# A change to a kernel

A Trainium2 kernel in raw Bass. Each change is traced through the code before it is run; then its result is given, and at the end why.

## The inputs

From the reference program:

~~~python
kernel_name = 'mk_dlrm_tower_d1_rec_r8_107fd1'
~~~

The reference program's inputs, by name, type and shape:

~~~text
dense_ctx: float32 [2048, 16]
ids: int32 [2048, 39]
tbl_0: float32 [125000, 64]
tbl_1: float32 [1250, 64]
tbl_2: float32 [1000, 64]
tbl_3: float32 [1000, 64]
tbl_4: float32 [1000, 64]
tbl_5: float32 [1000, 64]
tbl_6: float32 [1250, 64]
tbl_7: float32 [1250, 64]
tbl_8: float32 [1250, 64]
tbl_9: float32 [1000, 64]
tbl_10: float32 [1000, 64]
tbl_11: float32 [1250, 64]
tbl_12: float32 [1000, 64]
tbl_13: float32 [125000, 64]
tbl_14: float32 [12500, 64]
tbl_15: float32 [1250, 64]
tbl_16: float32 [1250, 64]
tbl_17: float32 [12500, 64]
tbl_18: float32 [125000, 64]
tbl_19: float32 [1000, 64]
tbl_20: float32 [1250, 64]
tbl_21: float32 [1000, 64]
tbl_22: float32 [12500, 64]
tbl_23: float32 [12500, 64]
tbl_24: float32 [1250, 64]
tbl_25: float32 [1250, 64]
tbl_26: float32 [1000, 64]
tbl_27: float32 [1250, 64]
tbl_28: float32 [1250, 64]
tbl_29: float32 [1250, 64]
tbl_30: float32 [1250, 64]
tbl_31: float32 [1250, 64]
tbl_32: float32 [12500, 64]
tbl_33: float32 [1250, 64]
tbl_34: float32 [1000, 64]
tbl_35: float32 [1250, 64]
tbl_36: float32 [1000, 64]
tbl_37: float32 [12500, 64]
tbl_38: float32 [12500, 64]
W_top1: float32 [144, 512]
b_top1: float32 [512]
W_top2: float32 [512, 256]
b_top2: float32 [256]
W_top3: float32 [256, 1]
L0_rec_inner_w: float32 [128, 39]
~~~

## The kernel

This version passes the check below.

~~~python
from contextlib import ExitStack
import concourse.bass as bass
import numpy as np
from concourse import mybir
F32 = mybir.dt.float32
BF16 = mybir.dt.bfloat16
F16 = mybir.dt.float16
F32R = mybir.dt.float32r
I32 = mybir.dt.int32
ALU = mybir.AluOpType
ACT = mybir.ActivationFunctionType
AX = mybir.AxisListType
P = 128
B, F, E, U = 2048, 39, 64, 128
D, H1, H2 = 16, 512, 256
TB = 128
NB = 2 * TB
STEPS = B // NB
KP = 125
PAIR_CH = [8] * 6 + [10]
PAIRS = len(PAIR_CH)
N_ONEHOT = 2 * PAIRS
MAX_CH = max(PAIR_CH)
PARTS = 3
J = 3
EG = 22
PITCH = J * EG
KT = J * F
UNITS = EG // 2
ORDER = [(g // 2, g % 2, j) for g in range(EG) for j in range(J) if g + EG * j < E]
QUADS = len(ORDER) // 4
FIRST_OF_UNIT = [min(n for n, o in enumerate(ORDER) if o[0] == u) for u in range(UNITS)] + [E]
XR = 4
SQ = 3
OHR = 3
STAGES = 4
HALVES = (slice(0, 4), slice(4, N_ONEHOT))
JOBS = [
    ("look", (0, 0), -0.9), ("look", (0, 1), -0.8), ("mlp", 0, 3), ("look", (1, 0), 3.5),
    ("look", (1, 1), 4.5), ("mlp", 1, 6.5), ("look", (2, 0), 7), ("look", (2, 1), 7),
    ("mlp", 2, 9.5), ("look", (3, 0), 10), ("look", (3, 1), 10.5), ("mlp", 3, 11.5),
    ("look", (4, 0), 12), ("look", (4, 1), 12.5), ("look", (5, 0), 13.5), ("look", (5, 1), 13.5),
    ("look", (6, 0), 15.5), ("look", (6, 1), 17),
]
assert len(JOBS) % 2 == 0
START = -4
TURN_AT = [-1.2, -1.2] + [2 * u - 4.3 for u in range(2, UNITS)]
TURN_LAG = 0.2
HIGH_LAG = -0.1
LOW_LAG = 0.5
QUAD_AT = [2 * ORDER[4 * q + 3][0] + ORDER[4 * q + 3][1] for q in range(QUADS)]
SQUARE_LAG = 0.1
ADD_LAG = 0.6
JOB_LAG = 0.4
FILL_LAG = 0.6
READ_LAG = -0.2
HOT_LEAD = 2.7
HOT_AT = [at - HOT_LEAD for kind, what, at in JOBS if kind == "look" and what[1] == 0]
CAST_AT = max(HOT_AT) + 1
def mlp_jobs(s):
    for n, (kind, part, at) in enumerate(JOBS):
        if kind == "mlp":
            yield n, max(at, EG - 0.6) if part >= 2 and isinstance(s, int) and s == STEPS - 1 else at
def last_in_ring(n, ring, slot):
    return max(m for m in range(n) if m % ring == slot)
def timetable(rows, s):
    steps = [(at + k * EG, k, name, n) for k in (-1, 0, 1) for at, name, n in rows(s + k)
             if START <= at + k * EG < START + EG]
    return [step[1:] for step in sorted(steps, key=lambda step: step[0])]
LOOKS = 2 * PAIRS
MLP_READS = [2, 4, 6, 7]
MLPS = MLP_READS[-1]
def build(nc, tables, ids, ids_by_field, dense_t, w_t, w1, b1, w2, b2, w3, out):
    with ExitStack() as ctx:
        def sb(name, shape, dt):
            return ctx.enter_context(nc.sbuf_tensor(name, shape, dt))
        def pb(name, shape, dt):
            return ctx.enter_context(nc.psum_tensor(name, shape, dt))
        def sem(name):
            return ctx.enter_context(nc.semaphore(name))
        x_all = sb("x_all", [P, 4, F * PITCH], F32)
        x = [x_all[:, k, :] for k in range(4)]
        x_slots = [t.rearrange("p (f c) -> p f c", c=PITCH) for t in x]
        stage = [x_all[0:KP, 2:4, :].rearrange("p k c -> p (k c)")[:, k * 2 * MAX_CH * E:][:, 0:2 * ch * E]
                 .rearrange("p (q c e) -> p q c e", q=2, c=ch)
                 for k, ch in [(n % STAGES, ch) for n, ch in enumerate(PAIR_CH)]]
        idx = [sb(f"idx{k}", [P, F], I32) for k in range(4)]
        idb = sb("idb", [KP, N_ONEHOT, NB], I32)
        idh = sb("idh", [KP, N_ONEHOT, NB], F16)
        onehot = [sb(f"onehot{k}", [KP, MAX_CH, 2, NB], BF16) for k in range(OHR)]
        table = [sb(f"table{k}", [KP, 2, ch, PARTS, E], BF16) for k, ch in enumerate(PAIR_CH)]
        row_no = {ch: sb(f"row_no{ch}", [KP, ch], F32) for ch in sorted(set(PAIR_CH))}
        xh = sb("xh", [KT, XR, 2, NB], F32R)
        xl = sb("xl", [KT, XR, 2, NB], F32R)
        wj = [sb(f"wj{j}", [KT, U], F32) for j in range(J)]
        wjh = [sb(f"wjh{j}", [KT, U], F32R) for j in range(J)]
        wjl = [sb(f"wjl{j}", [KT, U], F32R) for j in range(J)]
        ident = sb("ident", [P, P], F32)
        ones = sb("ones", [P, P], F32)
        sq = [sb(f"sq{k}", [P, 4 * NB], F32) for k in range(SQ)]
        acc_all = sb("acc_all", [P, 2, 4 * NB], F32)
        acc = [acc_all[:, k, :] for k in range(2)]
        z = [sb(f"z{k}", [P, NB], F32) for k in range(2)]
        dense = sb("dense", [P, B], F32R)
        dense_f = acc_all[0:D, :, :].rearrange("p k c -> p (k c)")
        y = [sb(f"y{k}", [1, NB], F32) for k in range(2)]
        w1z = sb("w1z", [P, H1], F32)
        w1d = sb("w1d", [P, H1], F32R)
        w2s = sb("w2s", [P, H1 // P, H2], F32)
        w3s = sb("w3s", [P, H2 // P], F32)
        b1s = sb("b1s", [P, H1 // P], F32)
        b2s = sb("b2s", [P, H2 // P], F32)
        h1 = sb("h1", [P, H1 // P, NB], F32)
        w1d_f = h1[0:D, 0:2, :].rearrange("p k c -> p (k c)")
        h2 = sb("h2", [P, H2 // P, NB], F32)
        delta = [pb(f"delta{k}", [P, 4 * NB], F32) for k in range(2)]
        turned = [pb(f"turned{k}", [P, 2, 2, TB], F32) for k in range(2)]
        side = [pb(f"side{k}", [P, 512], F32) for k in range(2)]
        idx_in = [sem(f"idx_in{k}") for k in range(4)]
        gathered = [sem(f"gathered{k}") for k in range(4)]
        idb_in = [sem(f"idb_in{half}") for half in range(2)]
        tables_in = [sem(f"tables_in{k}") for k in range(PAIRS)]
        wj_in = sem("wj_in")
        mlp_in = sem("mlp_in")
        rest_in = sem("rest_in")
        stored = [sem(f"stored{k}") for k in range(2)]
        pads_zero = sem("pads_zero")
        ones_set = sem("ones_set")
        wj_zero = sem("wj_zero")
        dense_zero = sem("dense_zero")
        ident_set = sem("ident_set")
        rows_set = sem("rows_set")
        part1 = sem("part1")
        rest1 = sem("rest1")
        part2 = sem("part2")
        split = sem("split")
        cast = sem("cast")
        hot = sem("hot")
        looked = sem("looked")
        filled = sem("filled")
        turned_up = sem("turned_up")
        xh_ready = sem("xh_ready")
        xl_ready = sem("xl_ready")
        dense_high = sem("dense_high")
        dense_low = sem("dense_low")
        wj_high = sem("wj_high")
        wj_low = sem("wj_low")
        projected = sem("projected")
        squared = sem("squared")
        summed = sem("summed")
        z_ready = sem("z_ready")
        mlp_done = sem("mlp_done")
        mlp_read = sem("mlp_read")
        out_row = out.rearrange("b o -> o b")
        at_units = lambda s: s * UNITS
        at_quads = lambda s: s * QUADS
        at_sums = lambda s: s * (QUADS - 1)
        at_looks = lambda s: (s + 1) * LOOKS
        at_pairs = lambda s: (s + 1) * PAIRS
        at_mlps = lambda s: (s - 1) * 4
        at_reads = lambda s: (s - 1) * MLPS
        def in_range(s, first=0, last=STEPS - 1):
            return not isinstance(s, int) or first <= s <= last
        def wait(eng, semaphore, value):
            if not isinstance(value, int) or value > 0:
                eng.wait_ge(semaphore, value)
        def supersteps(eng, step, first, last):
            assert (last - first) % 2 == 1
            with eng.Fori(0, (last - first + 1) // 2) as i:
                for k in range(2):
                    step(i * 2 + (first + k), (first + k) % 2)
        with nc.Block() as block:
            @block.sync
            def _(sp):
                def load_idx(s, k):
                    sp.dma_start(idx[k][:, :], ids[bass.ds((s * 2 + k % 2) * TB, TB), :]).then_inc(idx_in[k], 16)
                def load_idb(s):
                    for half, fields in enumerate(HALVES):
                        src = ids_by_field[fields, bass.ds(s * NB, NB)]
                        sp.dma_start(idb[:, fields, :], src.partition_broadcast(KP)).then_inc(idb_in[half], 16)
                load_idx(0, 0)
                load_idx(0, 1)
                load_idb(0)
                for k, ch in enumerate(PAIR_CH):
                    if k >= STAGES:
                        sp.wait_ge(split, k - STAGES + 1)
                    for q in range(2):
                        sp.dma_start(stage[k][:, q, :, :], tables[2 * k + q].rearrange("(p c) e -> p c e", c=ch)).then_inc(tables_in[k], 16)
                    if k == STAGES - 1:
                        sp.dma_start(dense_f[:, :], dense_t).then_inc(mlp_in, 16)
                        sp.dma_start(w1d_f[:, :], w1[P:P + D, :]).then_inc(mlp_in, 16)
                        sp.wait_ge(wj_zero, J)
                        for j in range(J):
                            sp.dma_start(wj[j][j:KT:J, :], w_t).then_inc(wj_in, 16)
                load_idx(1, 2)
                load_idx(1, 3)
                sp.wait_ge(cast, 2)
                load_idb(1)
                sp.dma_start(w1z[:, :], w1[0:P, :]).then_inc(rest_in, 16)
                sp.dma_start(w2s[:, :, :], w2.rearrange("(k p) n -> p k n", p=P)).then_inc(rest_in, 16)
                with nc.allow_non_contiguous_dma(reason="small vectors, once"):
                    sp.dma_start(w3s[:, :], w3.rearrange("(k p) o -> p (k o)", p=P)).then_inc(rest_in, 16)
                    sp.dma_start(b1s[:, :], b1.rearrange("(k p) -> p k", p=P)).then_inc(stored[0], 16)
                    sp.dma_start(b2s[:, :], b2.rearrange("(k p) -> p k", p=P)).then_inc(stored[1], 16)
                def step(s, p):
                    for k in (2 * p, 2 * p + 1):
                        sp.wait_ge(gathered[k], (s - p) * (8 * (F - N_ONEHOT)))
                        load_idx(s, k)
                    sp.wait_ge(cast, s * 2)
                    load_idb(s)
                supersteps(sp, step, 2, STEPS - 1)
                sp.wait_ge(cast, STEPS * 2)
                load_idb(STEPS - 1)
                for k in range(2):
                    sp.wait_ge(stored[k], 16 + 16 * (STEPS // 2))
            @block.gpsimd
            def _(pool):
                def gather(s, p, first=False):
                    if not first:
                        pool.wait_ge(turned_up, at_units(s - 1))
                    for k in (2 * p, 2 * p + 1):
                        pool.wait_ge(idx_in[k], 16 if first else s * 8 + (16 - 8 * p))
                        if not first:
                            pool.nop(nofuse=True)
                        for f in range(N_ONEHOT, F):
                            pool.indirect_dma_start(
                                x_slots[k][:, f, 0:E], None, tables[f],
                                bass.IndirectOffsetOnAxis(idx[k][:, f:f + 1], 0),
                            ).then_inc(gathered[k], 16)
                for ch, rows in row_no.items():
                    pool.iota(rows[:, :], [[1, ch]], base=0, channel_multiplier=ch,
                              allow_small_or_imprecise_dtypes=True).then_inc(rows_set, 1)
                pool.wait_ge(ones_set, 1)
                pool.affine_select(ident[:, :], ones[:, :], [[-1, P]], ALU.is_equal, 0.0,
                                   base=0, channel_multiplier=1).then_inc(ident_set, 1)
                gather(0, 0, first=True)
                pool.wait_ge(split, PAIRS)
                gather(1, 1, first=True)
                supersteps(pool, gather, 2, STEPS - 1)
            @block.tensor
            def _(pe):
                def free_bank(s, n):
                    known = isinstance(s, int)
                    for back in range(3):
                        for m in reversed(range(n if back == 0 else len(JOBS))):
                            kind, what = JOBS[m][:2]
                            there = not known or (s - back >= 1 if kind == "mlp" else -1 <= s - back < STEPS - 1)
                            if m % 2 == n % 2 and there:
                                if kind == "look":
                                    pe.wait_ge(filled, at_looks(s - back) + 2 * what[0] + what[1] + 1)
                                else:
                                    pe.wait_ge(mlp_read, at_reads(s - back) + MLP_READS[what])
                                return
                def look_up(s, n, k, h):
                    free_bank(s, n)
                    if h == 0:
                        pe.wait_ge(hot, at_pairs(s) + k + 1)
                    if isinstance(s, int) and s == -1 and h == 0:
                        pe.wait_ge(split, k + 1)
                    for q in range(2):
                        for c in range(PAIR_CH[k]):
                            mm = pe.matmul(side[n % 2][:, q * PARTS * E:(q + 1) * PARTS * E],
                                           onehot[k % OHR][:, c, q, h * TB:(h + 1) * TB],
                                           table[k][:, q, c, :, :].rearrange("p r e -> p (r e)"),
                                           start=c == 0, stop=c == PAIR_CH[k] - 1)
                    mm.then_inc(looked, 1)
                def mlp(s, n, part, p):
                    if part == 0:
                        pe.wait_ge(z_ready, s)
                    free_bank(s, n)
                    bank = side[n % 2]
                    if part < 2:
                        for m in range(2):
                            cols = slice((2 * part + m) * P, (2 * part + m + 1) * P)
                            o = bank[:, m * NB:(m + 1) * NB]
                            pe.matmul(o, w1z[:, cols], z[1 - p][:, :], start=True, stop=False)
                            mm = pe.matmul(o, w1d[:, cols], dense[:, bass.ds((s - 1) * NB, NB)],
                                           start=False, stop=True)
                    elif part == 2:
                        for m in range(2):
                            for k in range(H1 // P):
                                if m == 0:
                                    pe.wait_ge(mlp_read, at_reads(s) + k + 1)
                                mm = pe.matmul(bank[:, m * NB:(m + 1) * NB], w2s[:, k, m * P:(m + 1) * P],
                                               h1[:, k, :], start=k == 0, stop=k == H1 // P - 1)
                    else:
                        for k in range(H2 // P):
                            pe.wait_ge(mlp_read, at_reads(s) + MLP_READS[1] + k + 1)
                            mm = pe.matmul(bank[0:1, 0:NB], w3s[:, k:k + 1], h2[:, k, :],
                                           start=k == 0, stop=k == H2 // P - 1)
                    mm.then_inc(mlp_done, 1)
                def transpose(s, u, p):
                    if u == 0:
                        for k in (2 * p, 2 * p + 1):
                            pe.wait_ge(gathered[k], (s - p + 2) * (8 * (F - N_ONEHOT)))
                        pe.wait_ge(filled, at_looks(s))
                    wait(pe, xl_ready, at_units(s) + (u - 1 if u >= 2 else 0))
                    for g in range(2):
                        for h in range(2):
                            e0 = 2 * u + g
                            mm = pe.transpose(turned[u % 2][0:KT, g, h, :], x[2 * p + h][:, e0:e0 + EG * (KT - 1) + 1:EG],
                                              ident[:, :])
                    mm.then_inc(turned_up, 1)
                def project(s, group):
                    u, g = group // 2, group % 2
                    if g == 0:
                        pe.wait_ge(xl_ready, at_units(s) + u + 1)
                    for n in range(len(ORDER)):
                        if ORDER[n][:2] != (u, g):
                            continue
                        j = ORDER[n][2]
                        quad = n // 4
                        if n % 4 == 0:
                            wait(pe, squared, at_quads(s) + quad - 1)
                        o = delta[quad % 2][:, (n % 4) * NB:(n % 4 + 1) * NB]
                        pe.matmul(o, wjh[j][:, :], xh[:, u % XR, g, :], start=True, stop=False)
                        pe.matmul(o, wjh[j][:, :], xl[:, u % XR, g, :], start=False, stop=False)
                        mm = pe.matmul(o, wjl[j][:, :], xh[:, u % XR, g, :], start=False, stop=True)
                        if n % 4 == 3:
                            mm.then_inc(projected, 1)
                def rows(s):
                    todo = []
                    if in_range(s):
                        todo += [(TURN_AT[u] + TURN_LAG, "transpose", u) for u in range(UNITS)]
                        todo += [(g, "project", g) for g in range(EG)]
                    if in_range(s, last=STEPS - 2):
                        todo += [(at + JOB_LAG, "look up", n) for n, (kind, _, at) in enumerate(JOBS) if kind == "look"]
                    if in_range(s, first=1, last=STEPS):
                        todo += [(at + JOB_LAG, "mlp", n) for n, at in mlp_jobs(s)]
                    return todo
                def step(s, p):
                    for k, name, n in timetable(rows, s):
                        if name == "transpose":
                            transpose(s + k, n, (p + k) % 2)
                        elif name == "project":
                            project(s + k, n)
                        elif name == "look up":
                            look_up(s + k, n, *JOBS[n][1])
                        else:
                            mlp(s + k, n, JOBS[n][1], (p + k) % 2)
                pe.wait_ge(ident_set, 1)
                for n, (kind, what, _) in enumerate(JOBS):
                    if kind == "look":
                        look_up(-1, n, *what)
                pe.wait_ge(pads_zero, 2)
                pe.wait_ge(wj_low, J)
                step(-1, 1)
                step(0, 0)
                pe.wait_ge(pads_zero, 4)
                pe.wait_ge(dense_low, 4)
                pe.wait_ge(rest_in, 16 * 3)
                supersteps(pe, step, 1, STEPS - 2)
                step(STEPS - 1, 1)
                step(STEPS, 0)
            @block.scalar
            def _(act):
                def cast_ids(s, half):
                    fields = HALVES[half]
                    act.wait_ge(idb_in[half], s * 16 + 16)
                    if half == 0:
                        wait(act, hot, at_pairs(s - 1))
                    act.activation(idh[:, fields, :], idb[:, fields, :], ACT.Copy).then_inc(cast, 1)
                def free_xr(s, u):
                    last = u - XR if u >= XR else last_in_ring(UNITS, XR, u % XR)
                    wait(act, projected, at_quads(s if u >= XR else s - 1) + (FIRST_OF_UNIT[last + 1] - 1) // 4 + 1)
                def high_half(s, u):
                    act.wait_ge(turned_up, at_units(s) + u + 1)
                    free_xr(s, u)
                    act.activation(xh[:, u % XR, :, :], turned[u % 2][0:KT, :, :, :].rearrange("p g h b -> p g (h b)"),
                                   ACT.Copy).then_inc(xh_ready, 1)
                def square(s, quad, p):
                    act.wait_ge(projected, at_quads(s) + quad + 1)
                    if quad == 0:
                        to = acc[p]
                    else:
                        wait(act, summed, at_sums(s) + quad - 1 - (SQ - 1))
                        to = sq[(quad - 1) % SQ]
                    act.activation(to[:, :], delta[quad % 2][:, :], ACT.Square).then_inc(squared, 1)
                def read_mlp(s, n, part, p):
                    act.wait_ge(mlp_done, at_mlps(s) + part + 1)
                    bank = side[n % 2]
                    if part < 3:
                        to, bias = ((h1, b1s), (h1, b1s), (h2, b2s))[part]
                        for m in range(2):
                            k = 2 * part + m if part < 2 else m
                            act.activation(to[:, k, :], bank[:, m * NB:(m + 1) * NB], ACT.Relu,
                                           bias=bias[:, k:k + 1]).then_inc(mlp_read, 1)
                    else:
                        act.wait_ge(stored[1 - p], s * 8 + 8 * p)
                        act.activation(y[1 - p][:, :], bank[0:1, 0:NB], ACT.Copy).then_inc(mlp_read, 1)
                        act.wait_ge(mlp_read, at_reads(s) + MLPS)
                        act.dma_start(out_row[:, bass.ds((s - 1) * NB, NB)], y[1 - p][:, :]).then_inc(stored[1 - p], 16)
                def rows(s):
                    todo = []
                    if in_range(s):
                        todo += [(TURN_AT[u] + HIGH_LAG, "high half", u) for u in range(UNITS)]
                        todo += [(QUAD_AT[q] + SQUARE_LAG, "square", q) for q in range(QUADS)]
                    if in_range(s, first=1, last=STEPS):
                        todo += [(at + JOB_LAG + READ_LAG, "read mlp", n) for n, at in mlp_jobs(s)]
                    if in_range(s, last=STEPS - 2):
                        todo += [(CAST_AT + 0.1 * half, "cast ids", half) for half in range(2)]
                    return todo
                def step(s, p):
                    for k, name, n in timetable(rows, s):
                        if name == "high half":
                            high_half(s + k, n)
                        elif name == "square":
                            square(s + k, n, (p + k) % 2)
                        elif name == "read mlp":
                            read_mlp(s + k, n, JOBS[n][1], (p + k) % 2)
                        else:
                            cast_ids(s + k + 2, n)
                cast_ids(0, 0)
                cast_ids(0, 1)
                for k in range(PAIRS + 1):
                    if k < PAIRS:
                        act.wait_ge(tables_in[k], 32)
                        act.activation(table[k][:, :, :, 0, :], stage[k], ACT.Copy).then_inc(part1, 1)
                    if k:
                        act.wait_ge(rest1, k)
                        act.activation(table[k - 1][:, :, :, 1, :], stage[k - 1], ACT.Copy).then_inc(part2, 1)
                    if k == STAGES - 1:
                        act.wait_ge(wj_in, 16 * J)
                        for j in range(J):
                            act.activation(wjh[j][:, :], wj[j][:, :], ACT.Copy).then_inc(wj_high, 1)
                        act.wait_ge(mlp_in, 32)
                        act.wait_ge(dense_zero, 2)
                        act.activation(dense[0:D, :], dense_f[:, :], ACT.Copy).then_inc(dense_high, 1)
                        act.activation(dense[64:64 + D, :], dense_f[:, :], ACT.Copy).then_inc(dense_high, 1)
                        act.activation(w1d[0:D, :], w1d_f[:, :], ACT.Copy).then_inc(dense_high, 1)
                        act.activation(w1d[32:32 + D, :], w1d_f[:, :], ACT.Copy).then_inc(dense_high, 1)
                act.wait_ge(dense_low, 2)
                act.activation(dense[96:96 + D, :], dense[32:32 + D, :].bitcast(F32), ACT.Copy).then_inc(dense_low, 1)
                act.activation(w1d[96:96 + D, :], w1d[64:64 + D, :].bitcast(F32), ACT.Copy).then_inc(dense_low, 1)
                cast_ids(1, 0)
                cast_ids(1, 1)
                step(-1, 1)
                step(0, 0)
                for k in range(2):
                    act.wait_ge(stored[k], 16)
                supersteps(act, step, 1, STEPS - 2)
                step(STEPS - 1, 1)
                step(STEPS, 0)
            @block.vector
            def _(dve):
                def make_hot(s, k):
                    dve.wait_ge(cast, (s + 1) * 2 + (1 if 2 * k + 2 <= HALVES[0].stop else 2))
                    if k >= OHR:
                        dve.wait_ge(looked, at_looks(s) + 2 * (k - OHR) + 2)
                    elif not (isinstance(s, int) and s == -1):
                        dve.wait_ge(looked, at_looks(s - 1) + 2 * last_in_ring(PAIRS, OHR, k) + 2)
                    ch = PAIR_CH[k]
                    for c in range(ch):
                        ins = dve.tensor_scalar(onehot[k % OHR][:, c, :, :], idh[:, 2 * k:2 * k + 2, :],
                                                row_no[ch][:, c:c + 1], None, ALU.is_equal)
                    ins.then_inc(hot, 1)
                def low_half(s, u):
                    dve.wait_ge(xh_ready, at_units(s) + u + 1)
                    dve.tensor_tensor(xl[:, u % XR, :, :], turned[u % 2][0:KT, :, :, :].rearrange("p g h b -> p g (h b)"),
                                      xh[:, u % XR, :, :].bitcast(F32), ALU.subtract).then_inc(xl_ready, 1)
                def fill(s, n, k, h, p):
                    dve.wait_ge(looked, at_looks(s) + 2 * k + h + 1)
                    parts = side[n % 2][:, 0:2 * PARTS * E].rearrange("p (q r e) -> p q e r", q=2, r=PARTS)
                    dve.tensor_reduce(x_slots[2 * p + h][:, 2 * k:2 * k + 2, 0:E], parts, AX.X, ALU.add).then_inc(filled, 1)
                def add(s, quad, p):
                    if quad == 0:
                        return
                    dve.wait_ge(squared, at_quads(s) + quad + 1)
                    if quad > 1:
                        dve.wait_ge(summed, at_sums(s) + quad - 1)
                    dve.tensor_tensor(acc[p][:, :], acc[p][:, :], sq[(quad - 1) % SQ][:, :], ALU.add).then_inc(summed, 1)
                    if quad == QUADS - 1:
                        dve.wait_ge(summed, at_sums(s) + quad)
                        dve.tensor_reduce(z[p][:, :], acc[p][:, :].rearrange("p (e b) -> p b e", e=4), AX.X,
                                          ALU.add).then_inc(z_ready, 1)
                def rows(s):
                    todo = []
                    if in_range(s):
                        todo += [(TURN_AT[u] + LOW_LAG, "low half", u) for u in range(UNITS)]
                        todo += [(QUAD_AT[q] + ADD_LAG, "add", q) for q in range(QUADS)]
                    if in_range(s, last=STEPS - 2):
                        todo += [(at + FILL_LAG, "fill", n) for n, (kind, _, at) in enumerate(JOBS) if kind == "look"]
                        todo += [(HOT_AT[k], "make hot", k) for k in range(PAIRS)]
                    return todo
                def step(s, p):
                    for k, name, n in timetable(rows, s):
                        if name == "low half":
                            low_half(s + k, n)
                        elif name == "add":
                            add(s + k, n, (p + k) % 2)
                        elif name == "fill":
                            fill(s + k, n, *JOBS[n][1], (p + k + 1) % 2)
                        else:
                            make_hot(s + k, n)
                dve.memset(ones[:, :], 1.0).then_inc(ones_set, 1)
                for j in range(J):
                    dve.memset(wj[j][:, :], 0.0).then_inc(wj_zero, 1)
                for t in x_slots[0:2]:
                    dve.memset(t[:, :, E:PITCH], 0.0).then_inc(pads_zero, 1)
                dve.memset(w1d[:, :].bitcast(F32), 0.0).then_inc(dense_zero, 1)
                dve.memset(dense[:, :].bitcast(F32), 0.0).then_inc(dense_zero, 1)
                dve.wait_ge(rows_set, len(row_no))
                make_hot(-1, 0)
                make_hot(-1, 1)
                def fill_first(pair):
                    for n, (kind, what, _) in enumerate(JOBS):
                        if kind == "look" and what[0] == pair:
                            fill(-1, n, *what, 0)
                for k in range(PAIRS + 1):
                    if k < PAIRS:
                        dve.wait_ge(part1, k + 1)
                        dve.tensor_tensor(stage[k], stage[k], table[k][:, :, :, 0, :], ALU.subtract).then_inc(rest1, 1)
                    if k:
                        dve.wait_ge(part2, k)
                        dve.tensor_tensor(table[k - 1][:, :, :, 2, :], stage[k - 1], table[k - 1][:, :, :, 1, :],
                                          ALU.subtract).then_inc(split, 1)
                    if k == PAIRS - 2:
                        dve.wait_ge(wj_high, J)
                        for j in range(J):
                            dve.tensor_tensor(wjl[j][:, :], wj[j][:, :], wjh[j][:, :].bitcast(F32), ALU.subtract).then_inc(wj_low, 1)
                        dve.wait_ge(dense_high, 4)
                        dve.tensor_tensor(dense[32:32 + D, :], dense_f[:, :], dense[0:D, :].bitcast(F32), ALU.subtract).then_inc(dense_low, 1)
                        dve.tensor_tensor(w1d[64:64 + D, :], w1d_f[:, :], w1d[0:D, :].bitcast(F32), ALU.subtract).then_inc(dense_low, 1)
                    if k >= 2:
                        fill_first(k - 2)
                        if k < PAIRS:
                            make_hot(-1, k)
                fill_first(PAIRS - 1)
                dve.wait_ge(split, PAIRS)
                for t in x_slots[2:4]:
                    dve.memset(t[:, :, E:PITCH], 0.0).then_inc(pads_zero, 1)
                step(-1, 1)
                step(0, 0)
                supersteps(dve, step, 1, STEPS - 2)
                step(STEPS - 1, 1)
                step(STEPS, 0)
def kernel(**inputs):
    import concourse.bacc as bacc
    from concourse.bass_utils import run_bass_kernel_spmd as run
    nc = bacc.Bacc("TRN2", target_bir_lowering=False, num_devices=1)
    arrays = {}
    def put(name, a):
        a = np.ascontiguousarray(a)
        arrays[name] = a
        return nc.dram_tensor(name, a.shape, mybir.dt.from_np(a.dtype), kind="ExternalInput").ap()
    small = []
    for ch in PAIR_CH:
        small += [f for f in range(F) if inputs[f"tbl_{f}"].shape[0] == KP * ch and f not in small][:2]
    slots = small + [f for f in range(F) if f not in small]
    ids = np.asarray(inputs["ids"])
    tables = [put(f"tbl_{f}", inputs[f"tbl_{f}"]) for f in slots]
    args = [
        put("ids", ids[:, slots]),
        put("ids_by_field", ids[:, small].T),
        put("dense_t", np.asarray(inputs["dense_ctx"]).T),
        put("w_t", np.asarray(inputs["L0_rec_inner_w"])[:, slots].T),
    ]
    args += [put(n, inputs[n]) for n in ("W_top1", "b_top1", "W_top2", "b_top2", "W_top3")]
    out = nc.dram_tensor("out", (B, 1), F32, kind="ExternalOutput").ap()
    build(nc, tables, *args, out)
    r = run(nc, [arrays], core_ids=[0])
    return r.results[0]["out"]
~~~

## The check

Each version is built for the chip and then run in the instruction-level simulator with its race detector on. The run must end, and the outputs must be finite and agree with the reference within bounds. A version can fail by a data race, a semaphore race, a deadlock, NaN or inf, wrong values, a read of memory that it has not written, or a refusal by the build. The simulator fills memory that was never written with NaN and refuses most reads of bytes that still belong to an earlier tile.

## Change 1, to the kernel above

~~~diff
--- before.py
+++ after.py
@@ -27,12 +27,14 @@
 PITCH = J * EG
 KT = J * F
 UNITS = EG // 2
-ORDER = [(g // 2, g % 2, j) for g in range(EG) for j in range(J) if g + EG * j < E]
-QUADS = len(ORDER) // 4
-FIRST_OF_UNIT = [min(n for n, o in enumerate(ORDER) if o[0] == u) for u in range(UNITS)] + [E]
+ORDER = [(u, j) for u in range(UNITS) for j in range(J) if 2 * u + 1 + EG * j < E]
+QUADS = len(ORDER) // 2
+FIRST_OF_UNIT = [min(n for n, o in enumerate(ORDER) if o[0] == u) for u in range(UNITS)] + [E // 2]
 XR = 4
-SQ = 3
-OHR = 3
+XS = 3
+MOVES = 3 * J
+SQ = 2
+OHR = 2
 STAGES = 4
 HALVES = (slice(0, 4), slice(4, N_ONEHOT))
 JOBS = [
@@ -43,12 +45,14 @@
     ("look", (6, 0), 15.5), ("look", (6, 1), 17),
 ]
 assert len(JOBS) % 2 == 0
+LEAD = 5.2
 START = -4
-TURN_AT = [-1.2, -1.2] + [2 * u - 4.3 for u in range(2, UNITS)]
+TURN_AT = [max(2 * u - LEAD, 0.3 * u - 3.6) for u in range(UNITS)]
 TURN_LAG = 0.2
 HIGH_LAG = -0.1
 LOW_LAG = 0.5
-QUAD_AT = [2 * ORDER[4 * q + 3][0] + ORDER[4 * q + 3][1] for q in range(QUADS)]
+PAIR_AT = [2 * u + 0.6 * j for u, j in ORDER]
+QUAD_AT = [PAIR_AT[2 * q + 1] + 0.6 for q in range(QUADS)]
 SQUARE_LAG = 0.1
 ADD_LAG = 0.6
 JOB_LAG = 0.4
@@ -92,9 +96,10 @@
         row_no = {ch: sb(f"row_no{ch}", [KP, ch], F32) for ch in sorted(set(PAIR_CH))}
         xh = sb("xh", [KT, XR, 2, NB], F32R)
         xl = sb("xl", [KT, XR, 2, NB], F32R)
-        wj = [sb(f"wj{j}", [KT, U], F32) for j in range(J)]
-        wjh = [sb(f"wjh{j}", [KT, U], F32R) for j in range(J)]
-        wjl = [sb(f"wjl{j}", [KT, U], F32R) for j in range(J)]
+        xs = [sb(f"xs{k}", [3 * F, J, 2, NB], F32R) for k in range(XS)]
+        w3t = sb("w3t", [3 * F, U], F32)
+        wh3 = sb("wh3", [3 * F, U], F32R)
+        ws = sb("ws", [3 * F, U], F32R)
         ident = sb("ident", [P, P], F32)
         ones = sb("ones", [P, P], F32)
         sq = [sb(f"sq{k}", [P, 4 * NB], F32) for k in range(SQ)]
@@ -126,7 +131,6 @@
         stored = [sem(f"stored{k}") for k in range(2)]
         pads_zero = sem("pads_zero")
         ones_set = sem("ones_set")
-        wj_zero = sem("wj_zero")
         dense_zero = sem("dense_zero")
         ident_set = sem("ident_set")
         rows_set = sem("rows_set")
@@ -143,8 +147,10 @@
         xl_ready = sem("xl_ready")
         dense_high = sem("dense_high")
         dense_low = sem("dense_low")
-        wj_high = sem("wj_high")
-        wj_low = sem("wj_low")
+        stacked = [sem(f"stacked{k}") for k in range(XS)]
+        w_high = sem("w_high")
+        w_low = sem("w_low")
+        w_ready = sem("w_ready")
         projected = sem("projected")
         squared = sem("squared")
         summed = sem("summed")
@@ -159,6 +165,9 @@
         at_pairs = lambda s: (s + 1) * PAIRS
         at_mlps = lambda s: (s - 1) * 4
         at_reads = lambda s: (s - 1) * MLPS
+        def at_stack(s, u):
+            uses = len(range(u % XS, UNITS, XS))
+            return (s * uses + u // XS + 1) * (16 * MOVES)
         def in_range(s, first=0, last=STEPS - 1):
             return not isinstance(s, int) or first <= s <= last
         def wait(eng, semaphore, value):
@@ -189,9 +198,8 @@
                     if k == STAGES - 1:
                         sp.dma_start(dense_f[:, :], dense_t).then_inc(mlp_in, 16)
                         sp.dma_start(w1d_f[:, :], w1[P:P + D, :]).then_inc(mlp_in, 16)
-                        sp.wait_ge(wj_zero, J)
-                        for j in range(J):
-                            sp.dma_start(wj[j][j:KT:J, :], w_t).then_inc(wj_in, 16)
+                        for c in range(3):
+                            sp.dma_start(w3t[c * F:(c + 1) * F, :], w_t).then_inc(wj_in, 16)
                 load_idx(1, 2)
                 load_idx(1, 3)
                 sp.wait_ge(cast, 2)
@@ -202,15 +210,28 @@
                     sp.dma_start(w3s[:, :], w3.rearrange("(k p) o -> p (k o)", p=P)).then_inc(rest_in, 16)
                     sp.dma_start(b1s[:, :], b1.rearrange("(k p) -> p k", p=P)).then_inc(stored[0], 16)
                     sp.dma_start(b2s[:, :], b2.rearrange("(k p) -> p k", p=P)).then_inc(stored[1], 16)
-                def step(s, p):
-                    for k in (2 * p, 2 * p + 1):
-                        sp.wait_ge(gathered[k], (s - p) * (8 * (F - N_ONEHOT)))
-                        load_idx(s, k)
-                    sp.wait_ge(cast, s * 2)
-                    load_idb(s)
-                supersteps(sp, step, 2, STEPS - 1)
-                sp.wait_ge(cast, STEPS * 2)
-                load_idb(STEPS - 1)
+                def restack(s, u):
+                    if u >= XS or not (isinstance(s, int) and s == 0):
+                        last = u - XS if u >= XS else last_in_ring(UNITS, XS, u % XS)
+                        sp.wait_ge(projected, at_quads(s if u >= XS else s - 1) + (FIRST_OF_UNIT[last + 1] - 1) // 2 + 1)
+                    to = xs[u % XS]
+                    for ready, half, copies in ((xh_ready, xh, (0, 2)), (xl_ready, xl, (1,))):
+                        sp.wait_ge(ready, at_units(s) + u + 1)
+                        for c in copies:
+                            for j in range(J):
+                                sp.dma_start(to[c * F:(c + 1) * F, j, :, :].bitcast(F32),
+                                             half[j:KT:J, u % XR, :, :].bitcast(F32)).then_inc(stacked[u % XS], 16)
+                def step(s, p, ids_too=True):
+                    for u in range(UNITS):
+                        restack(s, u)
+                        if u == 1 and ids_too:
+                            for k in (2 * p, 2 * p + 1):
+                                sp.wait_ge(gathered[k], (s - p + 2) * (8 * (F - N_ONEHOT)))
+                                load_idx(s + 2, k)
+                            sp.wait_ge(cast, s * 2 + 4)
+                            load_idb(s + 2)
+                for s in range(STEPS):
+                    step(s, s % 2, s + 2 < STEPS)
                 for k in range(2):
                     sp.wait_ge(stored[k], 16 + 16 * (STEPS // 2))
             @block.gpsimd
@@ -301,28 +322,22 @@
                             mm = pe.transpose(turned[u % 2][0:KT, g, h, :], x[2 * p + h][:, e0:e0 + EG * (KT - 1) + 1:EG],
                                               ident[:, :])
                     mm.then_inc(turned_up, 1)
-                def project(s, group):
-                    u, g = group // 2, group % 2
-                    if g == 0:
-                        pe.wait_ge(xl_ready, at_units(s) + u + 1)
-                    for n in range(len(ORDER)):
-                        if ORDER[n][:2] != (u, g):
-                            continue
-                        j = ORDER[n][2]
-                        quad = n // 4
-                        if n % 4 == 0:
-                            wait(pe, squared, at_quads(s) + quad - 1)
-                        o = delta[quad % 2][:, (n % 4) * NB:(n % 4 + 1) * NB]
-                        pe.matmul(o, wjh[j][:, :], xh[:, u % XR, g, :], start=True, stop=False)
-                        pe.matmul(o, wjh[j][:, :], xl[:, u % XR, g, :], start=False, stop=False)
-                        mm = pe.matmul(o, wjl[j][:, :], xh[:, u % XR, g, :], start=False, stop=True)
-                        if n % 4 == 3:
-                            mm.then_inc(projected, 1)
+                def project(s, n):
+                    u, j = ORDER[n]
+                    if j == 0:
+                        pe.wait_ge(stacked[u % XS], at_stack(s, u))
+                    quad = n // 2
+                    if n % 2 == 0:
+                        wait(pe, squared, at_quads(s) + quad - 1)
+                    mm = pe.matmul(delta[quad % 2][:, (n % 2) * 2 * NB:(n % 2 + 1) * 2 * NB], ws[:, :],
+                                   xs[u % XS][:, j, :, :].rearrange("p g b -> p (g b)"), start=True, stop=True)
+                    if n % 2 == 1:
+                        mm.then_inc(projected, 1)
                 def rows(s):
                     todo = []
                     if in_range(s):
                         todo += [(TURN_AT[u] + TURN_LAG, "transpose", u) for u in range(UNITS)]
-                        todo += [(g, "project", g) for g in range(EG)]
+                        todo += [(PAIR_AT[n], "project", n) for n in range(len(ORDER))]
                     if in_range(s, last=STEPS - 2):
                         todo += [(at + JOB_LAG, "look up", n) for n, (kind, _, at) in enumerate(JOBS) if kind == "look"]
                     if in_range(s, first=1, last=STEPS):
@@ -343,7 +358,7 @@
                     if kind == "look":
                         look_up(-1, n, *what)
                 pe.wait_ge(pads_zero, 2)
-                pe.wait_ge(wj_low, J)
+                pe.wait_ge(w_ready, 2)
                 step(-1, 1)
                 step(0, 0)
                 pe.wait_ge(pads_zero, 4)
@@ -361,8 +376,10 @@
                         wait(act, hot, at_pairs(s - 1))
                     act.activation(idh[:, fields, :], idb[:, fields, :], ACT.Copy).then_inc(cast, 1)
                 def free_xr(s, u):
+                    if isinstance(s, int) and s == 0 and u < XR:
+                        return
                     last = u - XR if u >= XR else last_in_ring(UNITS, XR, u % XR)
-                    wait(act, projected, at_quads(s if u >= XR else s - 1) + (FIRST_OF_UNIT[last + 1] - 1) // 4 + 1)
+                    act.wait_ge(stacked[last % XS], at_stack(s if u >= XR else s - 1, last))
                 def high_half(s, u):
                     act.wait_ge(turned_up, at_units(s) + u + 1)
                     free_xr(s, u)
@@ -374,7 +391,7 @@
                         to = acc[p]
                     else:
                         wait(act, summed, at_sums(s) + quad - 1 - (SQ - 1))
-                        to = sq[(quad - 1) % SQ]
+                        to = sq[(p + quad - 1) % SQ]
                     act.activation(to[:, :], delta[quad % 2][:, :], ACT.Square).then_inc(squared, 1)
                 def read_mlp(s, n, part, p):
                     act.wait_ge(mlp_done, at_mlps(s) + part + 1)
@@ -420,15 +437,17 @@
                         act.wait_ge(rest1, k)
                         act.activation(table[k - 1][:, :, :, 1, :], stage[k - 1], ACT.Copy).then_inc(part2, 1)
                     if k == STAGES - 1:
-                        act.wait_ge(wj_in, 16 * J)
-                        for j in range(J):
-                            act.activation(wjh[j][:, :], wj[j][:, :], ACT.Copy).then_inc(wj_high, 1)
+                        act.wait_ge(wj_in, 16 * 3)
+                        act.activation(wh3[:, :], w3t[:, :], ACT.Copy).then_inc(w_high, 1)
+                        act.activation(ws[0:64, :], w3t[0:64, :], ACT.Copy).then_inc(w_ready, 1)
                         act.wait_ge(mlp_in, 32)
                         act.wait_ge(dense_zero, 2)
                         act.activation(dense[0:D, :], dense_f[:, :], ACT.Copy).then_inc(dense_high, 1)
                         act.activation(dense[64:64 + D, :], dense_f[:, :], ACT.Copy).then_inc(dense_high, 1)
                         act.activation(w1d[0:D, :], w1d_f[:, :], ACT.Copy).then_inc(dense_high, 1)
                         act.activation(w1d[32:32 + D, :], w1d_f[:, :], ACT.Copy).then_inc(dense_high, 1)
+                act.wait_ge(w_low, 1)
+                act.activation(ws[64:2 * F, :], w3t[64:2 * F, :], ACT.Copy).then_inc(w_ready, 1)
                 act.wait_ge(dense_low, 2)
                 act.activation(dense[96:96 + D, :], dense[32:32 + D, :].bitcast(F32), ACT.Copy).then_inc(dense_low, 1)
                 act.activation(w1d[96:96 + D, :], w1d[64:64 + D, :].bitcast(F32), ACT.Copy).then_inc(dense_low, 1)
@@ -468,7 +487,7 @@
                     dve.wait_ge(squared, at_quads(s) + quad + 1)
                     if quad > 1:
                         dve.wait_ge(summed, at_sums(s) + quad - 1)
-                    dve.tensor_tensor(acc[p][:, :], acc[p][:, :], sq[(quad - 1) % SQ][:, :], ALU.add).then_inc(summed, 1)
+                    dve.tensor_tensor(acc[p][:, :], acc[p][:, :], sq[(p + quad - 1) % SQ][:, :], ALU.add).then_inc(summed, 1)
                     if quad == QUADS - 1:
                         dve.wait_ge(summed, at_sums(s) + quad)
                         dve.tensor_reduce(z[p][:, :], acc[p][:, :].rearrange("p (e b) -> p b e", e=4), AX.X,
@@ -493,8 +512,6 @@
                         else:
                             make_hot(s + k, n)
                 dve.memset(ones[:, :], 1.0).then_inc(ones_set, 1)
-                for j in range(J):
-                    dve.memset(wj[j][:, :], 0.0).then_inc(wj_zero, 1)
                 for t in x_slots[0:2]:
                     dve.memset(t[:, :, E:PITCH], 0.0).then_inc(pads_zero, 1)
                 dve.memset(w1d[:, :].bitcast(F32), 0.0).then_inc(dense_zero, 1)
@@ -515,9 +532,8 @@
                         dve.tensor_tensor(table[k - 1][:, :, :, 2, :], stage[k - 1], table[k - 1][:, :, :, 1, :],
                                           ALU.subtract).then_inc(split, 1)
                     if k == PAIRS - 2:
-                        dve.wait_ge(wj_high, J)
-                        for j in range(J):
-                            dve.tensor_tensor(wjl[j][:, :], wj[j][:, :], wjh[j][:, :].bitcast(F32), ALU.subtract).then_inc(wj_low, 1)
+                        dve.wait_ge(w_high, 1)
+                        dve.tensor_tensor(ws[64:3 * F, :], w3t[64:3 * F, :], wh3[64:3 * F, :].bitcast(F32), ALU.subtract).then_inc(w_low, 1)
                         dve.wait_ge(dense_high, 4)
                         dve.tensor_tensor(dense[32:32 + D, :], dense_f[:, :], dense[0:D, :].bitcast(F32), ALU.subtract).then_inc(dense_low, 1)
                         dve.tensor_tensor(w1d[64:64 + D, :], w1d_f[:, :], w1d[0:D, :].bitcast(F32), ALU.subtract).then_inc(dense_low, 1)
~~~

### Trace

1. Hunks in order.
 - Constants: `ORDER` becomes (u, j) pairs, `QUADS` divides by 2, `XS = 3` and `MOVES = 9` appear, `SQ` and `OHR` fall from 3 to 2.
 - Timetable: `TURN_AT`, `PAIR_AT` and `QUAD_AT` change.
 - Buffers: `wj/wjh/wjl` give way to `xs`, `w3t`, `wh3`, `ws`. Semaphores: `wj_zero/wj_high/wj_low` go; `stacked`, `w_high`, `w_low`, `w_ready` come, with `at_stack`.
 - SP: three weight loads; `restack`; id loads move inside a step unrolled over s = 0..7; the closing `wait_ge(cast, STEPS * 2)` and `load_idb(STEPS - 1)` are removed.
 - PE: `project` is one matmul of 512 columns; `w_ready` is awaited.
 - ACT: `free_xr` waits on `stacked`; the `sq` slot uses p; the weight split changes.
 - DVE: the `sq` slot uses p; the `wj` memsets go; the weight subtraction changes.

2. `ORDER`: 2u+1+22j < 64 allows j = 2 up to u = 9 (63) and refuses u = 10 (65). That is 32 entries, `QUADS` = 16, `FIRST_OF_UNIT` = 0, 3, ..., 30, 32. Each entry covers e = 2u+22j and the next one, so all 64 are covered once. A matmul writes 512 fp32, one 2 KiB bank, at column 0 or 512 of a two-bank `delta`. The wait `squared >= at_quads(s)+quad-1` frees the buffer of quad-2. This closes.

3. Space per partition in bytes: x_all 41184, idx 624, idb 14336, idh 7168, onehot 20480, tables 44544, row_no 72, xh+xl 16384, xs 18432, weights 1536, ident+ones 1024, sq 8192, acc 8192, z 2048, dense 8192, y 2048, w1z+w1d 4096, w2s 4096, small vectors 32, h1 4096, h2 2048. The sum is 208824. The Trainium skill's SBUF page gives about 208 KiB usable, 212992 bytes. About 4 KB remain, more than small alignment losses among these tensors would take.

4. Are the weights complete? `w3t` rows 0..116 come from three DMAs, awaited at 48. ACT writes `ws[0:64]` high; DVE writes `ws[64:117]` as `w3t - wh3` after `w_high`; ACT, after `w_low`, overwrites rows 64..77 with the high part. Rows 0..77 are high and 78..116 low. `xs` holds xh, xl, xh in thirds, so one product gives wh·xh + wh·xl + wl·xh. The DVE inputs both start at partition 64. PE awaits both `w_ready` increments. The values agree.

5. Are `restack` operands legal? `half[j:KT:J, ...]` takes partitions j, j+3, ..., 39 of them, stepping in dim 0; row 3f+j is field f, chunk j. The destination is rows cF..cF+38. Both sides are viewed as F32, so no cast occurs on the SP queue. Whether the builder wants an F32R matmul operand written as F32R is not printed; the passing `dense` also receives an F32-view memset, but alongside F32R writes, so a little doubt stays.

6. Could a `stacked` wait pass early? One use posts 9 × 16 = 144. Slot 0 serves u = 0, 3, 6, 9: (s, 0) waits for 576s+144. The next use of the slot is issued only after `projected` for u-3, which follows PE's wait for the full 144. For u = 3 the wait is (3-1)//2+1 = 2 quads, covering n = 0..3. The count cannot be filled by a later use. `high_half(u)` waits for `stacked` of u-4, and `low_half(u)` follows `xh_ready`, so both ring halves have been read before reuse.

7. `SQ = 2`: there are 15 sums per step, so global index 15s+quad-1 has the parity of p+quad-1. The wait `summed >= at_sums(s)+quad-2` covers the addition two earlier. The slot is free when written.

8. `OHR = 2`: does DVE block PE? `make_hot` k = 5 sits at 10.8 and needs `look (3,1)`, on PE at 10.9. Before 10.9 PE needs low half 5 (5.3), the pair 2 fills (7.6), hot 3 (7.3) and square 6 (ACT 9.3, needing add 4 at 7.8). All precede 10.8 on DVE. k = 6 at 12.8 needs `look (4,1)` at 12.9; PE needs fill (3,1) at 11.1, low half 6 at 7.3 and read mlp 3. No cycle. In the prologue, `fill_first(k - 2)` already awaits the same lookups.

9. Transposes against projections: `high_half(10)` at 14.7 needs `stacked` of unit 6, hence projections through unit 3, hence square 3 at 5.3. That lies earlier on ACT. At the wrap, `high_half(s, 1)` needs `stacked` of unit 9, which depends on projections through unit 6. No cycle here.

10. The removed SP block. `load_idb` adds 16 to each `idb_in[half]`. Do the new loads match the old count? Before: loads 0 and 1, then s = 2..7, then the closing extra load: nine, or 144 per half. After: loads 0 and 1, then `load_idb(s + 2)` under `if u == 1 and ids_too` with `step(s, s % 2, s + 2 < STEPS)`. That is s = 0..5, loads 2..7: eight, or 128 per half.

11. The consumer: ACT's `rows` still has `if in_range(s, last=STEPS - 2)` adding "cast ids", and runs `cast_ids(s + k + 2, n)`. `CAST_AT` = 12.8+1 = 13.8, so k = 0. In the prologue it takes 0 and 1; step 0 takes 2; the loop 1..6 takes 3..8. At s = 6 the call is `cast_ids(8, 0)` with `act.wait_ge(idb_in[half], s * 16 + 16)`, which is 144.

12. Could the loop skip that trip? `supersteps(act, step, 1, STEPS - 2)` runs three trips of two, s = 1..6, and s is symbolic, so `in_range` returns true. No other line increments `idb_in`; the b1 and b2 loads post on `stored`, the weights on `wj_in`. The semaphore stays at 128 and ACT waits for ever.

13. Consequence: ACT's later squares and high halves of step 6 do not issue, PE stalls on `squared` and `stacked`, and DVE on `xh_ready`. SP waits in `restack`; its remaining steps 6 and 7 have `ids_too` false, so no load is pending behind it.

14. Ranking: the missing ninth id load stops ACT on every schedule, in step 6. The buffers, slots and weights traced otherwise agree with their waits. The remaining doubt is a build refusal of `xs` as an F32R operand, which the printed lines do not support. The forecast is a hang.

Verdict before the run: it deadlocks (chance of passing: 3 in 100).

### Result

The version deadlocked.

~~~text
DeadlockException: Deadlock detected!
simulate(): machine quiescent with 9 timeline(s) still parked — deadlock:
  The program has branches, so an instruction said to be still to come may never run.
  Core 0: ACT is stuck at I-4362 (RegisterAlu, just before kernel.py:377): idb_in0 (Sem108) is 128 and must be >= 144. Everything found on this core that adds to it has run; SP I-809 (DMACopy, kernel.py:189) is the last in program order.
  Core 0: SP is stuck at I-1041 (DMACopy, kernel.py:222): xh_ready (Sem136) is 76 and must be >= 77. ACT I-3915 (Activation, kernel.py:386) adds 1 on each pass of its loop, and ACT is stuck in that loop at I-4362; 32 more instructions would add to it.
  Core 0: PE is stuck at I-3554 (Matmult, kernel.py:332): squared (Sem147) is 106 and must be >= 107. ACT I-3937 (Activation, kernel.py:395) adds 1 on each pass of its loop, and ACT is stuck in that loop at I-4362; 50 more instructions would add to it.
  Core 0: DVE is stuck at I-5393 (RegisterAlu, just before kernel.py:490): squared (Sem147) is 106 and must be >= 107. ACT I-3937 (Activation, kernel.py:395) adds 1 on each pass of its loop, and ACT is stuck in that loop at I-4362; 50 more instructions would add to it.
  Core 0: PL is stuck at I-5517 (EventSemaphore): barrier_Pool_Activation_PE_DVE_SP_gather (Sem96) is 0 and must be >= 4. ACT I-5508 (Drain, just after kernel.py:409) would add 1, but comes 95 instructions after I-4362, where ACT is stuck; 3 mor
~~~

## Trying a fix

Steps 10 to 12 found it: ACT's wait in `cast_ids(8, 0)` needs `idb_in0` at 144, but eight loads leave 128. The ninth load must return inside SP's step 6, because `restack` for unit 10, parked at `xh_ready` 77, needs ACT.

~~~diff
--- before.py
+++ after.py
@@ -231,4 +231,7 @@
                             sp.wait_ge(cast, s * 2 + 4)
                             load_idb(s + 2)
+                        if u == 1 and s == STEPS - 2:
+                            sp.wait_ge(cast, STEPS * 2)
+                            load_idb(STEPS - 1)
                 for s in range(STEPS):
                     step(s, s % 2, s + 2 < STEPS)
~~~

The ninth load brings each `idb_in[half]` to 144. Its wait for `cast` at 16 covers the casts of loads 0 to 7, the last of which ACT issues in step 5, so `idb` is free and no cycle arises at unit 1 of step 6. No space is added. The remaining risk lies in what the hang hid: the last two steps, the final outputs and their bounds. The traced counts hold there, so a pass is likely. Chance of passing: 88 in 100.

The patched version passed the check.

The pass confirms that one more id load per half is enough and that unit 1 of step 6 is a workable place for it; the patched version was not run on a chip. It cures the fault. The place need not be inside step 6, as the text before the patch has it: at the end of step 5, behind `restack(5, 10)`, the wait for `cast` at 16 is already met, and any place from there up to `restack(6, 10)` would serve. The stacked matmul, the rings of two and the unrolled SP steps all stay, and no overlap of the change is given up. The ninth load's data is never looked up, so taking step 6's conversion out of ACT's loop is another place to mend.

## Why change 1 failed

The rule is the code's own arithmetic: a wait for a count needs that many increments, and they must be issued from a place that does not itself depend on what the waiter does after that wait. Before the change, SP's loop waited only on `gathered` and `cast`, so it could finish and reach the load behind it while ACT was still in its own loop. That load fed a conversion which exists because ACT's `in_range(s, last=STEPS - 2)` admits step 6, where it runs `cast_ids(s + k + 2, n)` for s + 2 = 8. A chip would hang too (not run): the Trainium skill's hang page lists unsatisfiable semaphore waits as a cause.

The trace in hindsight. Steps 10 to 12 decided it, and they hold.

Step 13 is false in "DVE on `xh_ready`": DVE stops on `squared`, in `add` of quad 10 in step 6 (96 + 10 + 1 = 107). The engine on `xh_ready` is SP, at 66 + 11 = 77. The same step has PE stall on `stacked` as well, but PE stops on `squared` alone: the count 107 = 96 + 12 - 1 belongs to quad 12, entry 24 of `ORDER`, (8, 0), whose wait on `stacked` comes first and has passed.

Step 8 is false in "add 4 at 7.8". `ORDER[9]` is (3, 0), so `PAIR_AT` is 6.0, `QUAD_AT[4]` is 6.6, and the add falls at 7.2. Its ordering conclusion stands.

Step 5's doubt about `xs` as an operand written through an F32 view is settled for the build: the failing version was built and ran, and the patched version keeps those lines and passes.

To carry over. When a load loop is unrolled in Python while its consumer stays in a loop with a symbolic index, count both sides' trips: an apparently spare load after the loop may be what a surplus wait needs.
